# A change to a kernel

A Trainium2 kernel in raw Bass. Each change is traced through the code before it is run; then its result is given, and at the end why.

## The inputs

From the reference program:

~~~python
kernel_name = 'mk_seq_preln_d1_jaxref_r8_afb540'
_drawn_inputs = setup_inputs
def setup_inputs(seed: int=0):
    np.random.seed(seed)
    _w = jnp.asarray
    def _L0_attn_setup():
        import jax, jax.numpy as jnp
        import numpy as np
        DIM = 128
        HEADS = 16
        HEAD_DIM = 64
        key = jax.random.key(seed)
        ks = jax.random.split(key, 6)
        inner = HEADS * HEAD_DIM
        s = 0.02
        return {'x': jax.random.normal(ks[0], (2, 256, DIM), dtype=jnp.float32), 'Wq': jax.random.normal(ks[1], (DIM, inner), dtype=jnp.float32) * s, 'Wk': jax.random.normal(ks[2], (DIM, inner), dtype=jnp.float32) * s, 'Wv': jax.random.normal(ks[3], (DIM, inner), dtype=jnp.float32) * s, 'Wo': jax.random.normal(ks[4], (inner, DIM), dtype=jnp.float32) * s, 'bo': jax.random.normal(ks[5], (DIM,), dtype=jnp.float32) * s}
    _L0_attn_in = _L0_attn_setup()
    def _L0_ffn_setup():
        import jax, jax.numpy as jnp
        import numpy as np
        B, S, D_IN, D_OUT = (16, 512, 128, 128)
        ACT_BITS = 8
        QB = float(2 ** (ACT_BITS - 1) - 1)
        key = jax.random.key(seed)
        k1, k2, k3 = jax.random.split(key, 3)
        x = jax.random.normal(k1, (B, S, D_IN), dtype=jnp.float32)
        ternary_weight = jax.random.randint(k2, (D_OUT, D_IN), 0, 3, dtype=jnp.int32)
        bias = jax.random.normal(k3, (D_OUT,), dtype=jnp.float32)
        act_scale = (jnp.max(jnp.abs(x)) / QB).astype(jnp.float32)
        return {'x': x, 'ternary_weight': ternary_weight, 'bias': bias, 'act_scale': act_scale}
    _L0_ffn_in = _L0_ffn_setup()
    _d = {'L0_attn_x': _L0_attn_in['x'], 'L0_attn_Wq': _L0_attn_in['Wq'], 'L0_attn_Wk': _L0_attn_in['Wk'], 'L0_attn_Wv': _L0_attn_in['Wv'], 'L0_attn_Wo': _L0_attn_in['Wo'], 'L0_attn_bo': _L0_attn_in['bo'], 'L0_ffn_ternary_weight': _L0_ffn_in['ternary_weight'], 'L0_ffn_bias': _L0_ffn_in['bias'], 'L0_ffn_act_scale': _L0_ffn_in['act_scale']}
    _x0 = _d['L0_attn_x']
    _d['L0_attn_x'] = jax.random.normal(jax.random.fold_in(jax.random.key(seed), 1), (1, 2048, 128), dtype=_x0.dtype)
    del _x0
    return _d
def setup_inputs(seed=0):
    import zlib
    import numpy as np
    out = dict(_drawn_inputs(seed))
    spreads = {}
    factors = {'L0_attn_Wq': 8.0,
     'L0_attn_Wk': 8.0,
     'L0_attn_Wv': 4.546,
     'L0_attn_Wo': 4.562,
     'L0_attn_bo': 3.103}
    for name, (base, spread) in spreads.items():
        noise = np.random.default_rng([zlib.crc32(name.encode()), seed]).standard_normal(out[name].shape)
        drawn = base * np.exp(spread * noise) if base else spread * noise
        out[name] = jnp.asarray(drawn.astype(out[name].dtype))
    for name, factor in factors.items():
        out[name] = (out[name] * factor).astype(out[name].dtype)
    return out
~~~

## The kernel

This version passes the check below. Parts that the changes do not touch are left out, as marked.

~~~python
from contextlib import ExitStack
import numpy as np
import concourse.bass as bass
from concourse import mybir
F32 = mybir.dt.float32
F32R = mybir.dt.float32r
BF16 = mybir.dt.bfloat16
I32 = mybir.dt.int32
ALU = mybir.AluOpType
ACT = mybir.ActivationFunctionType
AX = mybir.AxisListType
P = 128
SEQ, DIM = 2048, 128
HEADS, HEAD = 16, 64
PAIRS = HEADS // 2
BLOCK = 512
BLOCKS = SEQ // BLOCK
TILES = SEQ // P
# ... lines 19 to 25 stand in the diff
MASKED = -1e30
LOWEST = -3e38
SCALE = 1.0 / 8.0
EPS = 1e-5
QB = 127.0
ROUND = 1.5 * 2.0 ** 23
HI, LO = 0, 1
A, B = 0, 1
UNIT = [(b, j) for b in range(BLOCKS) for j in range(PER_BLOCK * (b + 1))]
ITEM = [(b, h, r, ch) for b in range(BLOCKS) for h in (A, B) for r in range(PER_BLOCK) for ch in range(b + 1)]
UNIT0 = [UNIT.index((b, 0)) for b in range(BLOCKS)]
# ... lines 37 to 50 stand in the diff
    def __add__(self, n):
        return Pair(self.off + n, self.i)
    @property
    def parity(self):
        return self.off % 2
# ... lines 56 to 61 stand in the diff
    def count(self, per_pair, c):
        least = per_pair * self.off + c
        if self.i is None:
            return least if least > 0 else None
        assert least > 0, (per_pair, self.off, c)
        return self.i * (2 * per_pair) + least
def wait(eng, sem, value):
    if value is not None:
        eng.wait_ge(sem, value)
def at_step(pair, s):
    return (pair + 1, s - UNITS) if s >= UNITS else (pair, s)
def events_at(pair, s):
    now, u = at_step(pair, s)
    if u in EVENTS:
# ... lines 76 to 81 stand in the diff
    found = []
    for k in (2 * u + AHEAD, 2 * u + AHEAD + 1):
        of, k = (now + 1, k - ITEMS) if k >= ITEMS else (now, k)
# ... lines 85 to 89 left out
def build(nc, x, wq, wk, wv, wo, bo, tw, fbias, ascale, out):
    with ExitStack() as ctx:
        def sb(name, shape, dt=F32):
            return ctx.enter_context(nc.sbuf_tensor(name, shape, dt))
        def ps(name, shape):
            return ctx.enter_context(nc.psum_tensor(name, shape, F32))
        def sem(name):
            return ctx.enter_context(nc.semaphore(name))
        x_sb = sb("x_sb", [P, TILES, DIM])
        xn = sb("xn", [P, TILES, DIM])
        xT = [sb(f"xT_{n}", [P, SEQ], F32R) for n in ("hi", "lo")]
# ... lines 101 to 104 left out
        ky = [[sb(f"ky_{i}{h}", [P, SEQ], F32R) for h in "ab"] for i in range(2)]
        qx = [[sb(f"qx_{i}{h}", [P, SEQ], F32R) for h in "ab"] for i in range(2)]
        qy = [[sb(f"qy_{i}{h}", [P, BLOCK], F32R) for h in "ab"] for i in range(2)]
        v_sb = [sb(f"v_{i}", [P, TILES, 2 * HEAD]) for i in range(2)]
        probs = [sb(f"probs_{i}", [P, 2, BLOCK]) for i in range(RING)]
        acc = [sb(f"acc_{i}", [P, 2, BLOCK]) for i in range(2)]
        part_max = sb("part_max", [P, BLOCKS, 2 * PER_BLOCK, BLOCKS + 1])
        row_max = [sb(f"row_max_{i}", [P, 2 * PER_BLOCK]) for i in range(2)]
        shift = [sb(f"shift_{i}", [2 * PER_BLOCK, P], F32R) for i in range(2)]
# ... lines 114 to 119 stand in the diff
        ident_b = sb("ident_b", [P, P], BF16)
        mask_kq = sb("mask_kq", [P, P], BF16)
        mask_qk = sb("mask_qk", [P, P])
        ones = sb("ones", [P, HEAD])
        stats = sb("stats", [P, TILES, 6])
        mean_var = sb("mean_var", [P, TILES, 2])
        root = sb("root", [P, TILES])
        inv = sb("inv", [P, TILES])
        fix = sb("fix", [P, TILES])
        eps = sb("eps", [P, 1])
        bo_sb = sb("bo_sb", [P, 1])
        fbias_sb = sb("fbias_sb", [P, DIM])
        scale_sb = sb("scale_sb", [P, 1])
        tw_i = sb("tw_i", [P, P], I32)
        tw_f = sb("tw_f", [P, P])
        twT = sb("twT", [P, P])
        st_ps = [ps(f"st_{i}", [P, 2, BLOCK]) for i in range(2)]
        max_ps = [ps(f"max_{i}", [P, BLOCK]) for i in range(2)]
        o_ps = ps("o_ps", [P, BLOCK])
        misc = ps("misc", [P, BLOCK])
        x_in = [sem(f"x_in{c}") for c in range(BLOCKS)]
        small_in = sem("small_in")
# ... lines 142 to 145 left out
        consts = sem("consts")
        dconsts = sem("dconsts")
        chain = sem("chain")
        root_done = sem("root_done")
        xn_done = sem("xn_done")
# ... lines 151 to 156 stand in the diff
        k_twice = [sem(f"k_twice{c}") for c in range(BLOCKS)]
        qy_in = [sem(f"qy_in{i}") for i in range(2)]
        max_made = sem("max_made")
        max_taken = sem("max_taken")
        row_max_done = sem("row_max_done")
        scores_done = sem("scores_done")
        probs_done = sem("probs_done")
        values_done = sem("values_done")
        acc_dve = sem("acc_dve")
# ... lines 166 to 184 stand in the diff
        QY_DMAS = 16 * (2 + 2 * PER_BLOCK)
        def acc_ready(eng, pair, b):
# ... lines 187 to 195 left out
                wait(eng, acc_pool, pair.count(ACC_POOL_PAIR, ACC_POOL0[b] + max(j, 1)))
        def unit_before(pair, u, n):
# ... lines 198 to 227 stand in the diff
                for n, w in enumerate((wq, wk, wv)):
                    sp.dma_start(w_raw[:, n, :], w.rearrange("k (n c) -> k n c", c=P)[:, pair.index, :]
# ... lines 230 to 260 left out
            sp.dma_start(bo_sb[:, :], bo.rearrange("(p o) -> p o", o=1)).then_inc(small_in, 16)
            sp.dma_start(fbias_sb[:, :], fbias.rearrange("(o d) -> o d", o=1).to_broadcast((P, DIM))).then_inc(small_in, 16)
# ... lines 263 to 279 stand in the diff
                            load_wo(of)
                            if (of + 1).exists:
                                load_qkv(of + 1)
                    elif kind == "shift" and not (arg == 1):
# ... lines 284 to 295 stand in the diff
            def project(kind, pair, c):
                n = "qkv".index(kind)
                at = slice(BLOCK * c, BLOCK * (c + 1))
# ... lines 299 to 304 left out
            def project_v(pair, n):
                for half in range(2):
# ... lines 307 to 310 left out
                    mm = pe.matmul(to, xT[LO][:, at], w, start=False, stop=True, skip_group_check=True)
                mm.then_inc(filled["v"], 1)
# ... lines 313 to 319 stand in the diff
                elif kind == "shift":
                    wait(pe, row_max_done, pair.count(BLOCKS, arg + 1))
                    pe.transpose(misc[0:2 * PER_BLOCK, 0:P], row_max[arg % 2][:, :], ident[:, :]
                                 ).then_inc(filled["shift"], 1)
                elif kind == "sum":
                    acc_ready(pe, pair, arg)
                    pe.matmul(misc[0:HEAD, :], ones[:, :], acc[arg % 2][:, A, :], start=True, stop=True)
                    pe.matmul(misc[HEAD:P, :], ones[:, :], acc[arg % 2][:, B, :], start=True, stop=True
                              ).then_inc(filled["sum"], 1)
                elif kind == "out":
                    wait(pe, o_scaled, pair.count(BLOCKS, arg + 1))
                    if arg == 0:
# ... lines 332 to 337 stand in the diff
            def item(pair, k):
                b, h, r, ch = ITEM[k]
                if h == A and r == 0 and ch == 0:
                    wait(pe, drained["q"], pair.count(BLOCKS, b + 1))
# ... lines 342 to 347 left out
            def scores(pair, u):
# ... lines 349 to 356 left out
                for h in (A, B):
# ... lines 358 to 365 left out
                    mm = pe.matmul(to[:, c0:BLOCK], ky[pair.parity][h][:, keys], qy[b % 2][h][:, c0:BLOCK],
                                   start=False, stop=True, skip_group_check=True)
                mm.then_inc(scores_done, 1)
# ... lines 369 to 375 stand in the diff
                last = j == PER_BLOCK * (b + 1) - 1
                for h in (A, B):
                    mm = pe.matmul(o_ps[HEAD * h:HEAD * (h + 1), c0:BLOCK],
                                   v_sb[pair.parity][:, j, HEAD * h:HEAD * (h + 1)],
                                   probs[u % RING][:, h, c0:BLOCK], start=(j == 0), stop=last,
# ... lines 381 to 435 stand in the diff
                at = slice(BLOCK * arg, BLOCK * (arg + 1))
                if kind in ("k", "q"):
                    wait(act, filled[kind], pair.count(BLOCKS, arg + 1))
                    to = (kx if kind == "k" else qx)[pair.parity]
                    act.copy(to[A][0:HEAD, at], misc[0:HEAD, :])
                    act.copy(to[B][HEAD:P, at], misc[HEAD:P, :]).then_inc(hi_done[kind], 1)
                elif kind == "v":
                    wait(act, filled["v"], pair.count(TILES // 2, arg + 1))
                    act.copy(v_sb[pair.parity][:, 2 * arg:2 * arg + 2, :],
                             misc.rearrange("p (t s c) -> p t s c", t=2, s=2)[:, :, HI, :]).then_inc(hi_done["v"], 1)
                elif kind == "shift":
# ... lines 447 to 452 stand in the diff
                wait(act, scores_done, pair.count(UNITS, u + 1))
                wait(act, values_done, pair.count(UNITS, u + 1 - RING))
                of, v = unit_before(pair, u, RING)
# ... lines 456 to 458 left out
                               scale=SCALE).then_inc(probs_done, 1)
            def copy_out(pair, b):
# ... lines 461 to 498 stand in the diff
                at = slice(BLOCK * arg, BLOCK * (arg + 1))
                if kind in ("k", "q"):
# ... lines 501 to 507 left out
                elif kind == "v":
                    wait(dve, hi_done["v"], pair.count(TILES // 2, arg + 1))
                    v = v_sb[pair.parity][:, 2 * arg:2 * arg + 2, :]
                    dve.tensor_tensor(v, misc.rearrange("p (t s c) -> p t s c", t=2, s=2)[:, :, LO, :], v, ALU.add
# ... lines 512 to 525 stand in the diff
                wait(dve, max_made, pair.count(ITEMS, k + 1))
                if ch < b:
# ... lines 528 to 543 left out
            def add_up(pair, u):
                b, j = UNIT[u]
                c0 = first_column(b, j)
                wait(dve, probs_done, pair.count(UNITS, u + 1))
                if j == 0:
                    wait(dve, filled["sum"], pair.count(BLOCKS, -1))
                    dve.tensor_copy(acc[0][:, :, :], probs[u % RING][:, :, :]).then_inc(acc_dve, 1)
                else:
                    wait(dve, acc_dve, pair.count(PER_BLOCK, j))
                    dve.tensor_tensor(acc[0][:, :, c0:BLOCK], acc[0][:, :, c0:BLOCK], probs[u % RING][:, :, c0:BLOCK],
                                      ALU.add).then_inc(acc_dve, 1)
            def split_weights(pair):
                wait(dve, wraw_in, pair.count(48, 48))
                wait(dve, filled["q"], pair.count(BLOCKS, 0))
                wait(dve, filled["v"], pair.count(TILES // 2, 0))
                dve.tensor_copy(w_split[:, :, HI, :], w_raw[:, :, :]).then_inc(w_hi, 1)
# ... lines 560 to 565 stand in the diff
                ins.then_inc(chain, 1)
                dve.wait_ge(chain, steps[0])
            def invert_roots(ts):
                var = mean_var[:, ts, 1]
                link(dve.reciprocal(inv[:, ts], root[:, ts]))
                link(dve.tensor_scalar(fix[:, ts], var, EPS, None, ALU.add))
                link(dve.tensor_tensor(fix[:, ts], fix[:, ts], inv[:, ts], ALU.mult))
# ... lines 573 to 701 stand in the diff
                    return
                c0 = first_column(b, j)
# ... lines 704 to 706 left out
                if j == 1:
                    wait(pool, filled["sum"], pair.count(BLOCKS, b - 1))
                    pool.tensor_tensor(to[:, :, :], probs[(u - 1) % RING][:, :, :], probs[u % RING][:, :, :],
                                       ALU.add).then_inc(acc_pool, 1)
                else:
# ... lines 712 to 717 stand in the diff
                    add_up(now, u)
            all_steps(pool, step)
# ... lines 720 to 735 left out
~~~

## The check

Each version is built for the chip and then run in the instruction-level simulator with its race detector on. The run must end, and the outputs must be finite and agree with the reference within bounds. A version can fail by a data race, a semaphore race, a deadlock, NaN or inf, wrong values, a read of memory that it has not written, or a refusal by the build. The simulator fills memory that was never written with NaN and refuses most reads of bytes that still belong to an earlier tile. The race detector takes semaphore waits and drains, with what follows from them, as order. Queue order serves between TensorE's matmuls and transposes, except in the row-tile case below; on another engine it does not order a compute instruction's write after an earlier compute instruction's read, whatever the distance. It also counts as data races, when nothing orders them, two engines on one PSUM bank and 32-partition quadrant, reads included; two matmuls from different row tiles of one tiling mode into one bank and quadrant; and two Pool instructions in which different Q7 cores both read or both write the same 16 partitions, the cores being counted from each operand's start partition. A wait on an engine's compute instruction covers its earlier compute instructions. Most reads of SBUF or PSUM bytes last written under another tensor's name are refused, padding included.

## Change 1, to the kernel above

~~~diff
--- before.py
+++ after.py
@@ -19,7 +19,7 @@
 PER_BLOCK = BLOCK // P
 UNITS = sum(PER_BLOCK * (b + 1) for b in range(BLOCKS))
 ITEMS = 2 * UNITS
-AHEAD = 40
+AHEAD = 44
 RING = 5
 FIRST = 8
 SMALLEST_N = 256
@@ -37,14 +37,35 @@
 ITEM_END = [max(k for k, it in enumerate(ITEM) if it[0] == b) + 1 for b in range(BLOCKS)]
 EVENTS = {
     2: ("sum", -1, 3), 5: ("out", -1, 3), 6: ("sum", 0, 0), 7: ("shift", 0, 2), 9: ("out", 0, 0),
-    14: ("sum", 0, 1), 17: ("out", 0, 1), 21: ("shift", 0, 3), 26: ("sum", 0, 2), 29: ("out", 0, 2),
-    25: ("shift", 1, 0), 33: ("shift", 1, 1),
-    8: ("k", 1, 0), 10: ("q", 1, 0), 12: ("k", 1, 1), 13: ("q", 1, 1), 16: ("k", 1, 2), 18: ("q", 1, 2),
-    20: ("k", 1, 3), 22: ("q", 1, 3),
-    19: ("v", 1, 0), 23: ("v", 1, 1), 24: ("v", 1, 2), 28: ("v", 1, 3), 30: ("v", 1, 4), 31: ("v", 1, 5),
+    14: ("sum", 0, 1), 17: ("out", 0, 1), 19: ("shift", 0, 3), 26: ("sum", 0, 2), 29: ("out", 0, 2),
+    25: ("shift", 1, 0), 31: ("shift", 1, 1),
+    8: ("k", 1, 0), 10: ("q", 1, 0), 11: ("k", 1, 1), 13: ("q", 1, 1), 16: ("k", 1, 2), 18: ("q", 1, 2),
+    22: ("k", 1, 3), 24: ("q", 1, 3),
+    15: ("v", 1, 0), 20: ("v", 1, 1), 23: ("v", 1, 2), 27: ("v", 1, 3), 28: ("v", 1, 4), 30: ("v", 1, 5),
     32: ("v", 1, 6), 34: ("v", 1, 7),
 }
-PER_PAIR = {"k": BLOCKS, "q": BLOCKS, "v": TILES // 2, "shift": BLOCKS, "sum": BLOCKS, "out": BLOCKS}
+LAST_EVENTS = {
+    20: ("yturn", 0, 0), 23: ("qturn", 0, 0), 24: ("prod", 0, 0),
+    25: ("yturn", 0, 1), 28: ("qturn", 0, 1), 30: ("prod", 0, 1),
+    31: ("yturn", 0, 2), 34: ("qturn", 0, 2), 35: ("prod", 0, 2),
+    46: ("yturn", 0, 3), 47: ("qturn", 0, 3), 48: ("prod", 0, 3),
+}
+PER_PAIR = {"k": BLOCKS, "q": BLOCKS, "v": TILES // 2, "shift": BLOCKS, "sum": BLOCKS, "out": BLOCKS,
+            "yturn": 0, "qturn": 0, "prod": 0}
+EVENT_KINDS = tuple(PER_PAIR)
+BEFORE = [
+    ("ln", 0), ("turn", 0), ("ln", 1), ("k", 0), ("end", "k", 0), ("q", 0), ("turn", 1), ("end", "q", 0),
+    ("items", 0, 4), ("v", 0), ("items", 4, 8), ("end", "v", 0), ("shift", 0), ("v", 1), ("ln", 2),
+    ("end", "v", 1), ("turn", 2), ("k", 1), ("ln", 3), ("end", "k", 1), ("turn", 3), ("q", 1), ("end", "q", 1),
+    ("unit", 0), ("items", 8, 12), ("k", 2), ("items", 12, 16), ("end", "k", 2),
+    ("unit", 1), ("q", 2), ("items", 16, 20), ("end", "q", 2),
+    ("unit", 2), ("v", 2), ("items", 20, 24), ("end", "v", 2), ("shift", 1), ("v", 3),
+    ("unit", 3), ("items", 24, 28), ("end", "v", 3), ("k", 3), ("items", 28, 32), ("end", "k", 3), ("q", 3),
+    ("unit", 4), ("items", 32, 36), ("end", "q", 3), ("v", 4), ("items", 36, 40), ("end", "v", 4),
+    ("unit", 5), ("v", 5), ("items", 40, 44), ("end", "v", 5), ("v", 6), ("items", 44, 48), ("end", "v", 6),
+    ("unit", 6), ("v", 7), ("items", 48, 54), ("end", "v", 7), ("sum", 0), ("items", 54, 57), ("end", "sum", 0),
+    ("unit", 7), ("items", 57, 60), ("shift", 2),
+]
 class Pair:
     def __init__(self, off, i=None):
         self.off, self.i = off, i
@@ -56,6 +77,9 @@
     @property
     def exists(self):
         return self.off >= 0 and (self.i is not None or self.off < PAIRS)
+    @property
+    def is_last(self):
+        return self.i is None and self.off == PAIRS - 1
     @property
     def index(self):
         return self.off if self.i is None else self.i * 2 + self.off
@@ -76,6 +100,9 @@
         kind, rel, arg = EVENTS[u]
         if (now + rel).exists:
             return [(kind, now + rel, arg)]
+    if pair.is_last and s in LAST_EVENTS:
+        kind, rel, arg = LAST_EVENTS[s]
+        return [(kind, pair, arg)]
     return []
 def items_at(pair, s):
     now, u = at_step(pair, s)
@@ -114,6 +141,7 @@
         junk = [sb(f"junk_{i}", [P, P]) for i in range(2)]
         o_raw = sb("o_raw", [P, BLOCK])
         o_norm = sb("o_norm", [P, BLOCK])
+        rec = sb("rec", [P, BLOCK // 32])
         recip = sb("recip", [P, BLOCK])
         yT = sb("yT", [P, SEQ])
         ident = sb("ident", [P, P])
@@ -151,6 +179,10 @@
         xt_turned = sem("xt_turned")
         xhi_done = sem("xhi_done")
         xlo_done = sem("xlo_done")
+        var_done = sem("var_done")
+        rec_done = sem("rec_done")
+        spread_done = sem("spread_done")
+        quant_done = sem("quant_done")
         filled = {k: sem(f"filled_{k}") for k in PER_PAIR}
         drained = {k: sem(f"drained_{k}") for k in PER_PAIR}
         hi_done = {k: sem(f"{k}_hi_done") for k in "kqv"}
@@ -166,19 +198,16 @@
         acc_pool = sem("acc_pool")
         o_copied = sem("o_copied")
         o_scaled = sem("o_scaled")
-        tail_pe = sem("tail_pe")
-        tail_act = sem("tail_act")
-        tail_pool = sem("tail_pool")
-        tail_dve = sem("tail_dve")
+        twt_turned = sem("twt_turned")
+        twt_done = sem("twt_done")
+        tw_done = sem("tw_done")
         out_done = sem("out_done")
         pool_chain = sem("pool_chain")
         scale_used = sb("scale_used", [P, 1])
         carrier = sb("carrier", [P, 1])
+        unclipped, clipped, quant, quantT = (
+            v_sb[0].rearrange("p t c -> p (t c)")[:, BLOCK * n:BLOCK * (n + 1)] for n in range(4))
         per_scale = sb("per_scale", [P, 1])
-        CHAIN_VAR = [3 + 8 * c + 2 for c in range(BLOCKS)]
-        TAIL_STEPS = 13
-        TAIL_DVE_Y, TAIL_DVE_VAR, TAIL_DVE_Q, TAIL_DVE_OUT = (
-            [TAIL_STEPS * b + n for b in range(BLOCKS)] for n in (1, 4, 11, 13))
         ACC_POOL = [PER_BLOCK * (b + 1) - 1 if b else 0 for b in range(BLOCKS)]
         ACC_POOL0 = [sum(ACC_POOL[:b]) for b in range(BLOCKS)]
         ACC_POOL_PAIR = sum(ACC_POOL)
@@ -198,30 +227,23 @@
             return (pair, u - n) if u >= n else (pair + -1, u - n + UNITS)
         def prev_event(pair, s):
             for t in range(s - 1, s - 1 - UNITS, -1):
-                if pair.i is None and pair.off == 0 and t < 0:
-                    return ("shift", pair, 1)
                 got = events_at(pair, t) if t >= 0 else events_at(pair + -1, t + UNITS)
                 if got:
                     return got[0]
+        def before_prev(n):
+            for e in reversed(BEFORE[:n]):
+                if e[0] in EVENT_KINDS:
+                    return e[0], Pair(0), e[1]
         block = ctx.enter_context(nc.Block())
-        V2 = TILES // 2
-        PROLOGUE = ([("k", 0), ("q", 0), ("items", 0, ITEM_END[0]), ("v", 0), ("v", 1), ("shift", 0),
-                     ("k", 1), ("q", 1), ("items", ITEM_END[0], ITEM_END[1]), ("k", 2), ("q", 2), ("k", 3), ("q", 3)]
-                    + [("v", n) for n in range(2, V2)] + [("items", ITEM_END[1], AHEAD), ("shift", 1)])
-        def prologue_prev(n):
-            for e in reversed(PROLOGUE[:n]):
-                if e[0] != "items":
-                    return e[0], Pair(0), e[1]
         def all_steps(eng, step):
-            for s in range(FIRST):
-                step(Pair(0), s)
             with eng.Fori(0, PAIRS // 2 - 1) as i:
                 for off in range(2):
                     for s in range(FIRST, FIRST + UNITS):
                         step(Pair(off, i), s)
-            for off in (PAIRS - 2, PAIRS - 1):
-                for s in range(FIRST, FIRST + UNITS):
-                    step(Pair(off), s)
+            for s in range(FIRST, FIRST + UNITS):
+                step(Pair(PAIRS - 2), s)
+            for s in range(FIRST, max(LAST_EVENTS) + 2):
+                step(Pair(PAIRS - 1), s)
         @block.sync
         def _(sp):
             def load_qkv(pair):
@@ -263,17 +285,21 @@
             sp.dma_start(scale_sb[:, :], ascale.to_broadcast((P, 1))).then_inc(small_in, 16)
             sp.dma_start(tw_i[:, :], tw).then_inc(small_in, 16)
             load_wo(Pair(0))
-            sp.wait_ge(dconsts, 1)
-            for e in PROLOGUE:
+            for e in BEFORE:
                 if e[0] == "k":
                     double_k(Pair(0), e[1])
                     if e[1] == 0:
                         load_qkv(Pair(1))
                 elif e[0] == "shift":
+                    sp.wait_ge(consts, 3)
                     fill_qy(Pair(0), e[1])
             def step(pair, s):
                 now, u = at_step(pair, s)
                 for kind, of, arg in events_at(pair, s):
+                    if kind == "prod":
+                        sp.wait_ge(drained["prod"], arg + 1)
+                        ts = slice(PER_BLOCK * arg, PER_BLOCK * (arg + 1))
+                        sp.dma_start(out_dram[:, ts, :], xn[:, ts, :]).then_inc(out_done, 16)
                     if kind == "k":
                         double_k(of, arg)
                         if arg == 0:
@@ -284,12 +310,8 @@
                         fill_qy(of, arg)
                 if u == 0 and now.exists and not (now.i is None and now.off == 0):
                     fill_qy(now, 1)
+            out_dram = out.rearrange("o (t p) d -> p (o t) d", p=P)
             all_steps(sp, step)
-            out_dram = out.rearrange("o (t p) d -> p (o t) d", p=P)
-            for b in range(BLOCKS):
-                ts = slice(PER_BLOCK * b, PER_BLOCK * (b + 1))
-                sp.wait_ge(tail_dve, TAIL_DVE_OUT[b])
-                sp.dma_start(out_dram[:, ts, :], xn[:, ts, :]).then_inc(out_done, 16)
             sp.wait_ge(out_done, 16 * BLOCKS)
         @block.tensor
         def _(pe):
@@ -313,7 +335,7 @@
             def event(kind, pair, arg, before):
                 if before:
                     wait(pe, drained[before[0]], before[1].count(PER_PAIR[before[0]], before[2] + 1))
-                if kind in "kq":
+                if kind in ("k", "q"):
                     project(kind, pair, arg)
                 elif kind == "v":
                     project_v(pair, arg)
@@ -332,6 +354,23 @@
                         wait(pe, wo_in[pair.parity], wo_loads(pair))
                     pe.matmul(misc[:, :], wo_sb[pair.parity][:, :], o_norm[:, :], start=True, stop=True
                               ).then_inc(filled["out"], 1)
+                elif kind == "yturn":
+                    pe.wait_ge(drained["out"], BLOCKS * (PAIRS - 1) + arg + 1)
+                    for r in range(PER_BLOCK):
+                        mm = pe.transpose(misc[:, P * r:P * (r + 1)],
+                                          yT[:, BLOCK * arg + P * r:BLOCK * arg + P * (r + 1)], ident[:, :])
+                    mm.then_inc(filled[kind], 1)
+                elif kind == "qturn":
+                    pe.wait_ge(quant_done, arg + 1)
+                    for r in range(PER_BLOCK):
+                        mm = pe.transpose(misc[:, P * r:P * (r + 1)], quant[:, P * r:P * (r + 1)], ident[:, :])
+                    mm.then_inc(filled[kind], 1)
+                elif kind == "prod":
+                    pe.wait_ge(twt_done, 1)
+                    for r in range(PER_BLOCK):
+                        mm = pe.matmul(misc[:, P * r:P * (r + 1)], quantT[:, P * r:P * (r + 1)], twT[:, :],
+                                       start=True, stop=True, skip_group_check=True)
+                    mm.then_inc(filled[kind], 1)
             def wo_loads(pair):
                 n = pair.off // 2 + 1
                 return 16 * n if pair.i is None else pair.i * 16 + 16 * n
@@ -369,7 +408,7 @@
             def values(pair, u):
                 b, j = UNIT[u]
                 if j == 0:
-                    wait(pe, drained["v"], pair.count(TILES // 2, TILES // 2))
+                    wait(pe, drained["v"], pair.count(TILES // 2, PER_BLOCK // 2 * (b + 1)))
                     wait(pe, o_copied, pair.count(BLOCKS, b))
                 wait(pe, probs_done, pair.count(UNITS, u + 1))
                 c0 = first_column(b, j)
@@ -381,55 +420,47 @@
                                    skip_group_check=True)
                 mm.then_inc(values_done, 1)
             pe.wait_ge(consts, 1)
-            for c in range(BLOCKS):
-                pe.wait_ge(xn_done, c + 1)
-                for r in range(PER_BLOCK):
-                    mm = pe.transpose(st_ps[c // 2][:, c % 2, P * r:P * (r + 1)], xn[:, PER_BLOCK * c + r, :],
-                                      ident[:, :])
-                mm.then_inc(xt_turned, 1)
-            pe.wait_ge(tail_pool, 1)
-            pe.transpose(max_ps[0][:, 0:P], tw_f[:, :], ident[:, :]).then_inc(tail_pe, 1)
-            pe.wait_ge(tail_act, 1)
-            pe.wait_ge(dconsts, 1)
-            pe.wait_ge(consts, 2)
-            for n, e in enumerate(PROLOGUE):
-                if e[0] == "items":
+            for n, e in enumerate(BEFORE):
+                if e[0] == "turn":
+                    c = e[1]
+                    pe.wait_ge(xn_done, c + 1)
+                    for r in range(PER_BLOCK):
+                        mm = pe.transpose(st_ps[c // 2][:, c % 2, P * r:P * (r + 1)], xn[:, PER_BLOCK * c + r, :],
+                                          ident[:, :])
+                    mm.then_inc(xt_turned, 1)
+                elif e[0] == "items":
                     for k in range(e[1], e[2]):
                         item(Pair(0), k)
-                else:
-                    if e[0] in "kq":
-                        pe.wait_ge(xlo_done, e[1] + 1)
-                    elif e[0] == "v":
-                        pe.wait_ge(xlo_done, e[1] // 2 + 1)
-                    event(e[0], Pair(0), e[1], prologue_prev(n))
+                elif e[0] == "unit":
+                    if e[1] == 0:
+                        pe.wait_ge(consts, 3)
+                        pe.wait_ge(xlo_done, BLOCKS)
+                    scores(Pair(0), e[1])
+                    if e[1]:
+                        values(Pair(0), e[1] - 1)
+                elif e[0] in EVENT_KINDS:
+                    if e[0] in ("k", "q", "v"):
+                        pe.wait_ge(xlo_done, e[1] + 1 if e[0] != "v" else e[1] // 2 + 1)
+                    if e == ("sum", 0):
+                        pe.wait_ge(dconsts, 1)
+                    event(e[0], Pair(0), e[1], before_prev(n))
+                if e == ("turn", 3):
+                    pe.wait_ge(tw_done, 1)
+                    pe.wait_ge(max_taken, ITEM_END[0])
+                    pe.transpose(max_ps[0][:, 0:P], tw_f[:, :], ident[:, :]).then_inc(twt_turned, 1)
+                    pe.wait_ge(twt_done, 1)
             def step(pair, s):
                 now, u = at_step(pair, s)
                 if now.exists:
                     scores(now, u)
                 for of, k in items_at(pair, s):
                     item(of, k)
-                for kind, of, arg in events_at(pair, s):
-                    event(kind, of, arg, prev_event(pair, s))
                 of, v = unit_before(now, u, 1)
                 if of.exists and (now.exists or u == 0):
                     values(of, v)
+                for kind, of, arg in events_at(pair, s):
+                    event(kind, of, arg, prev_event(pair, s))
             all_steps(pe, step)
-            for b in range(BLOCKS):
-                pe.wait_ge(tail_dve, TAIL_DVE_Y[b])
-                for r in range(PER_BLOCK):
-                    mm = pe.transpose(st_ps[0][:, 0, P * r:P * (r + 1)] if b % 2 == 0 else st_ps[0][:, 1, P * r:P * (r + 1)],
-                                      yT[:, BLOCK * b + P * r:BLOCK * b + P * (r + 1)], ident[:, :])
-                mm.then_inc(tail_pe, 1)
-                pe.wait_ge(tail_dve, TAIL_DVE_Q[b])
-                for r in range(PER_BLOCK):
-                    mm = pe.transpose(st_ps[1][:, b % 2, P * r:P * (r + 1)], probs[b % 2][:, 0, P * r:P * (r + 1)],
-                                      ident[:, :])
-                mm.then_inc(tail_pe, 1)
-                pe.wait_ge(tail_act, 1 + 2 * b + 2)
-                for r in range(PER_BLOCK):
-                    mm = pe.matmul(max_ps[b % 2][:, P * r:P * (r + 1)], probs[2 + b % 2][:, 0, P * r:P * (r + 1)],
-                                   twT[:, :], start=True, stop=True, skip_group_check=True)
-                mm.then_inc(tail_pe, 1)
         @block.scalar
         def _(act):
             def event(kind, pair, arg):
@@ -447,6 +478,15 @@
                     wait(act, qy_in[arg % 2], pair.count(2 * QY_DMAS, (arg // 2) * QY_DMAS))
                     wait(act, filled["shift"], pair.count(BLOCKS, arg + 1))
                     act.mul(shift[arg % 2][:, :], misc[0:2 * PER_BLOCK, 0:P], -1.0).then_inc(drained["shift"], 1)
+                elif kind == "yturn":
+                    take_root(arg, BLOCKS + arg + 1)
+                elif kind == "qturn":
+                    act.wait_ge(filled["qturn"], arg + 1)
+                    act.copy(quantT[:, :], misc[:, :]).then_inc(drained["qturn"], 1)
+            def take_root(c, n):
+                ts = slice(PER_BLOCK * c, PER_BLOCK * (c + 1))
+                act.wait_ge(var_done, n)
+                act.activation(root[:, ts], mean_var[:, ts, 1], ACT.Sqrt, bias=eps[:, :]).then_inc(root_done, 1)
             def exp(pair, u):
                 b, j = UNIT[u]
                 c0 = first_column(b, j)
@@ -461,38 +501,34 @@
                 wait(act, values_done, pair.count(UNITS, UNIT0[b] + PER_BLOCK * (b + 1)))
                 wait(act, o_scaled, pair.count(BLOCKS, b))
                 act.copy(o_raw[:, :], o_ps[:, :]).then_inc(o_copied, 1)
-            act.wait_ge(dconsts, 1)
-            for c in range(BLOCKS):
-                act.wait_ge(chain, CHAIN_VAR[c])
-                act.activation(root[:, PER_BLOCK * c:PER_BLOCK * (c + 1)],
-                               mean_var[:, PER_BLOCK * c:PER_BLOCK * (c + 1), 1], ACT.Sqrt, bias=eps[:, :]
-                               ).then_inc(root_done, 1)
-            for c in range(BLOCKS):
-                act.wait_ge(xt_turned, c + 1)
-                act.copy(xT[HI][:, BLOCK * c:BLOCK * (c + 1)], st_ps[c // 2][:, c % 2, :]).then_inc(xhi_done, 1)
-            act.wait_ge(tail_pe, 1)
-            act.copy(twT[:, :], max_ps[0][:, 0:P]).then_inc(tail_act, 1)
-            for e in PROLOGUE:
-                if e[0] != "items":
-                    event(e[0], Pair(0), e[1])
-            def step(pair, s):
-                now, u = at_step(pair, s)
+            def unit(now, u):
                 for b in range(BLOCKS):
                     of = now if b < BLOCKS - 1 else now + -1
                     if u == (UNIT0[b] + PER_BLOCK * (b + 1) + 1) % UNITS and of.exists:
                         copy_out(of, b)
                 if now.exists:
                     exp(now, u)
+            act.wait_ge(dconsts, 1)
+            for e in BEFORE:
+                if e[0] == "ln":
+                    take_root(e[1], e[1] + 1)
+                elif e[0] == "turn":
+                    c = e[1]
+                    act.wait_ge(xt_turned, c + 1)
+                    act.copy(xT[HI][:, BLOCK * c:BLOCK * (c + 1)], st_ps[c // 2][:, c % 2, :]).then_inc(xhi_done, 1)
+                elif e[0] == "unit":
+                    unit(Pair(0), e[1])
+                elif e[0] in EVENT_KINDS:
+                    event(e[0], Pair(0), e[1])
+                if e == ("turn", 3):
+                    act.wait_ge(twt_turned, 1)
+                    act.copy(twT[:, :], max_ps[0][:, 0:P]).then_inc(twt_done, 1)
+            def step(pair, s):
+                now, u = at_step(pair, s)
+                unit(now, u)
                 for kind, of, arg in events_at(pair, s):
                     event(kind, of, arg)
             all_steps(act, step)
-            for b in range(BLOCKS):
-                act.wait_ge(tail_dve, TAIL_DVE_VAR[b])
-                act.activation(root[:, PER_BLOCK * b:PER_BLOCK * (b + 1)],
-                               mean_var[:, PER_BLOCK * b:PER_BLOCK * (b + 1), 1], ACT.Sqrt, bias=eps[:, :]
-                               ).then_inc(tail_act, 1)
-                act.wait_ge(tail_pe, 1 + 3 * b + 2)
-                act.copy(probs[2 + b % 2][:, 0, :], st_ps[1][:, b % 2, :]).then_inc(tail_act, 1)
         @block.vector
         def _(dve):
             def event(kind, pair, arg):
@@ -512,14 +548,30 @@
                                       ).then_inc(drained["v"], 1)
                 elif kind == "sum":
                     wait(dve, filled["sum"], pair.count(BLOCKS, arg + 1))
-                    dve.reciprocal(recip[:, :], misc[:, :]).then_inc(drained["sum"], 1)
+                    dve.transpose(recip[:, :], misc[:, :]).then_inc(drained["sum"], 1)
                     wait(dve, drained["sum"], pair.count(BLOCKS, arg + 1))
+                    dve.reciprocal(rec[:, :], recip[:, 0:BLOCK:32]).then_inc(rec_done, 1)
+                    wait(dve, rec_done, pair.count(BLOCKS, arg + 1))
+                    dve.transpose(recip[:, :], rec[:, :].rearrange("p (s o) -> p s o", o=1).to_broadcast(
+                        (P, BLOCK // 32, 32))).then_inc(spread_done, 1)
+                    wait(dve, spread_done, pair.count(BLOCKS, arg + 1))
                     wait(dve, o_copied, pair.count(BLOCKS, arg + 1))
                     wait(dve, filled["out"], pair.count(BLOCKS, arg))
                     dve.tensor_tensor(o_norm[:, :], o_raw[:, :], recip[:, :], ALU.mult).then_inc(o_scaled, 1)
                 elif kind == "out":
                     wait(dve, filled["out"], pair.count(BLOCKS, arg + 1))
-                    dve.tensor_tensor(yT[:, at], misc[:, :], yT[:, at], ALU.add).then_inc(drained["out"], 1)
+                    if pair.is_last:
+                        dve.scalar_tensor_tensor(out=yT[:, at], in0=misc[:, :], scalar=bo_sb[:, :], in1=yT[:, at],
+                                                 op0=ALU.add, op1=ALU.add).then_inc(drained["out"], 1)
+                    else:
+                        dve.tensor_tensor(yT[:, at], misc[:, :], yT[:, at], ALU.add).then_inc(drained["out"], 1)
+                elif kind == "yturn":
+                    quantise(arg)
+                elif kind == "prod":
+                    ts = slice(PER_BLOCK * arg, PER_BLOCK * (arg + 1))
+                    dve.wait_ge(filled["prod"], arg + 1)
+                    dve.tensor_tensor(xn[:, ts, :], misc.rearrange("p (t d) -> p t d", d=DIM), x_sb[:, ts, :],
+                                      ALU.add).then_inc(drained["prod"], 1)
             def item(pair, k):
                 b, h, r, ch = ITEM[k]
                 row = PER_BLOCK * h + r
@@ -560,6 +612,11 @@
                 wait(dve, w_hi, pair.count(1, 1))
                 dve.tensor_tensor(w_split[:, :, LO, :], w_raw[:, :, :], w_split[:, :, HI, :].bitcast(F32),
                                    ALU.subtract).then_inc(w_done, 1)
+            def unit(now, u):
+                if now.exists and 1 <= u <= PER_BLOCK:
+                    add_up(now, u - 1)
+                if u == FIRST - 1 and (now + 1).exists and now.exists:
+                    split_weights(now + 1)
             steps = [0]
             def link(ins):
                 steps[0] += 1
@@ -573,129 +630,110 @@
                 link(dve.tensor_tensor(fix[:, ts], fix[:, ts], root[:, ts], ALU.add))
                 link(dve.tensor_scalar(fix[:, ts], fix[:, ts], 0.5, None, ALU.mult))
                 link(dve.reciprocal(inv[:, ts], fix[:, ts]))
+            def norm(c, n):
+                ts = range(PER_BLOCK * c, PER_BLOCK * (c + 1))
+                for t in ts:
+                    ins = dve.bn_stats(stats[:, t, :], x_sb[:, t, :])
+                link(ins)
+                for t in ts:
+                    ins = dve.bn_aggr(mean_var[:, t, :], stats[:, t, :])
+                ins.then_inc(var_done, 1)
+                dve.wait_ge(var_done, n)
+                dve.wait_ge(root_done, n)
+                invert_roots(slice(ts.start, ts.stop))
+                for t in ts:
+                    ins = dve.tensor_scalar(xn[:, t, :], x_sb[:, t, :], mean_var[:, t, 0:1], inv[:, t:t + 1],
+                                            ALU.subtract, ALU.mult)
+                return ins
+            def quantise(b):
+                ts = slice(PER_BLOCK * b, PER_BLOCK * (b + 1))
+                x2 = x_sb[:, ts, :]
+                dve.wait_ge(filled["yturn"], b + 1)
+                dve.tensor_tensor(x2, misc.rearrange("p (t d) -> p t d", d=DIM), x2, ALU.add
+                                  ).then_inc(drained["yturn"], 1)
+                dve.wait_ge(drained["yturn"], b + 1)
+                link(norm(b, BLOCKS + b + 1))
+                xq = xn[:, ts, :].rearrange("p t d -> p (t d)")
+                link(dve.tensor_scalar(xq, xq, per_scale[:, :], ROUND, ALU.mult, ALU.add))
+                dve.tensor_scalar(unclipped[:, :], xq, ROUND, scale_used[:, :], ALU.subtract, ALU.mult)
+                link(dve.tensor_scalar(clipped[:, :], xq, ROUND, QB, ALU.subtract, ALU.min))
+                number = unclipped[:, :].bitcast(I32)
+                link(dve.tensor_tensor(number, unclipped[:, :], unclipped[:, :], ALU.is_equal))
+                link(dve.tensor_scalar(clipped[:, :], clipped[:, :], -QB, scale_used[:, :], ALU.max, ALU.mult))
+                dve.wait_ge(filled["qturn"], b) if b else None
+                dve.memset(quant[:, :], 0.0)
+                link(dve.tensor_scalar(clipped[:, :], clipped[:, :], 1e4, -1e4, ALU.min, ALU.max))
+                dve.copy_predicated(quant[:, :], number, clipped[:, :]).then_inc(quant_done, 1)
+                bias = fbias_sb[:, :].rearrange("p (o d) -> p o d", o=1).to_broadcast((P, PER_BLOCK, DIM))
+                link(dve.tensor_tensor(x2, x2, bias, ALU.add))
             dve.memset(eps[:, :], EPS)
             dve.memset(ones[:, :], 1.0)
-            dve.memset(part_max[:, :, :, :], LOWEST)
-            for i in range(2):
-                dve.memset(qy[i][A][HEAD:P, :].bitcast(F32), 0.0)
-                dve.memset(qy[i][B][0:HEAD, :].bitcast(F32), 0.0)
-                dve.memset(ky[i][A][HEAD:P, :].bitcast(F32), 0.0)
-                dve.memset(ky[i][B][0:HEAD, :].bitcast(F32), 0.0)
-            link(dve.memset(yT[:, :], 0.0))
-            for i in range(2):
-                dve.memset(ky[i][A][HEAD:HEAD + 1, :].bitcast(F32), 1.0)
-                link(dve.memset(ky[i][B][0:1, :].bitcast(F32), 1.0))
+            link(dve.memset(part_max[:, :, :, :], LOWEST))
             dve.memset(carrier[:, :], 0.0).then_inc(dconsts, 1)
-            for c in range(BLOCKS):
-                dve.wait_ge(x_in[c], 16)
-                for t in range(PER_BLOCK * c, PER_BLOCK * (c + 1)):
-                    ins = dve.bn_stats(stats[:, t, :], x_sb[:, t, :])
-                link(ins)
-                for t in range(PER_BLOCK * c, PER_BLOCK * (c + 1)):
-                    ins = dve.bn_aggr(mean_var[:, t, :], stats[:, t, :])
-                link(ins)
-                assert steps[0] == CHAIN_VAR[c]
-                dve.wait_ge(root_done, c + 1)
-                invert_roots(slice(PER_BLOCK * c, PER_BLOCK * (c + 1)))
-                for t in range(PER_BLOCK * c, PER_BLOCK * (c + 1)):
-                    ins = dve.tensor_scalar(xn[:, t, :], x_sb[:, t, :], mean_var[:, t, 0:1], inv[:, t:t + 1],
-                                            ALU.subtract, ALU.mult)
-                ins.then_inc(xn_done, 1)
-            for c in range(BLOCKS):
-                dve.wait_ge(xhi_done, c + 1)
-                at = slice(BLOCK * c, BLOCK * (c + 1))
-                dve.tensor_tensor(xT[LO][:, at], st_ps[c // 2][:, c % 2, :], xT[HI][:, at].bitcast(F32), ALU.subtract
-                                  ).then_inc(xlo_done, 1)
-            split_weights(Pair(0))
-            dve.wait_ge(consts, 2)
-            for e in PROLOGUE:
-                if e[0] == "items":
+            for e in BEFORE:
+                if e[0] == "ln":
+                    dve.wait_ge(x_in[e[1]], 16)
+                    norm(e[1], e[1] + 1).then_inc(xn_done, 1)
+                    if e[1] == 0:
+                        split_weights(Pair(0))
+                elif e[0] == "turn":
+                    at = slice(BLOCK * e[1], BLOCK * (e[1] + 1))
+                    dve.wait_ge(xhi_done, e[1] + 1)
+                    dve.tensor_tensor(xT[LO][:, at], st_ps[e[1] // 2][:, e[1] % 2, :], xT[HI][:, at].bitcast(F32),
+                                      ALU.subtract).then_inc(xlo_done, 1)
+                elif e[0] == "items":
+                    dve.wait_ge(consts, 2)
                     for k in range(e[1], e[2]):
                         item(Pair(0), k)
-                else:
-                    event(e[0], Pair(0), e[1])
+                elif e[0] == "end":
+                    event(e[1], Pair(0), e[2])
+                elif e[0] == "unit":
+                    unit(Pair(0), e[1])
+            dve.wait_ge(small_in, 16 * 4)
+            dve.wait_ge(tw_done, 1)
+            link(dve.reciprocal(per_scale[:, :], scale_used[:, :]))
             def step(pair, s):
                 now, u = at_step(pair, s)
+                if s > FIRST:
+                    for kind, of, arg in events_at(pair, s - 1):
+                        event(kind, of, arg)
                 for of, k in items_at(pair, s):
                     item(of, k)
-                for kind, of, arg in events_at(pair, s):
-                    event(kind, of, arg)
-                if now.exists and 1 <= u <= PER_BLOCK:
-                    add_up(now, u - 1)
-                if u == PER_BLOCK + 1 and (now + 1).exists:
-                    split_weights(now + 1)
+                unit(now, u)
             all_steps(dve, step)
-            did = [0]
-            def tail(ins):
-                did[0] += 1
-                ins.then_inc(tail_dve, 1)
-                return did[0]
-            def tail_link(ins):
-                dve.wait_ge(tail_dve, tail(ins))
-            dve.wait_ge(small_in, 16 * 4)
-            dve.wait_ge(tail_pool, 1)
-            link(dve.reciprocal(per_scale[:, :], scale_used[:, :]))
-            dve.wait_ge(drained["out"], BLOCKS * PAIRS)
-            for b in range(BLOCKS):
-                ts = slice(PER_BLOCK * b, PER_BLOCK * (b + 1))
-                at = slice(BLOCK * b, BLOCK * (b + 1))
-                x2 = x_sb[:, ts, :]
-                tail_link(dve.tensor_scalar(yT[:, at], yT[:, at], bo_sb[:, :], None, ALU.add))
-                assert did[0] == TAIL_DVE_Y[b]
-                dve.wait_ge(tail_pe, 1 + 3 * b + 1)
-                tail_link(dve.tensor_tensor(x2, st_ps[0][:, b % 2, :].rearrange("p (t d) -> p t d", d=DIM), x2, ALU.add))
-                for t in range(ts.start, ts.stop):
-                    ins = dve.bn_stats(stats[:, t, :], x_sb[:, t, :])
-                tail_link(ins)
-                for t in range(ts.start, ts.stop):
-                    ins = dve.bn_aggr(mean_var[:, t, :], stats[:, t, :])
-                tail_link(ins)
-                assert did[0] == TAIL_DVE_VAR[b]
-                dve.wait_ge(tail_act, 1 + 2 * b + 1)
-                invert_roots(ts)
-                for t in range(ts.start, ts.stop):
-                    ins = dve.tensor_scalar(xn[:, t, :], x_sb[:, t, :], mean_var[:, t, 0:1], inv[:, t:t + 1],
-                                            ALU.subtract, ALU.mult)
-                tail_link(ins)
-                xq = xn[:, ts, :].rearrange("p t d -> p (t d)")
-                free = probs[4][:, 0, :]
-                whole = probs[4][:, 1, :]
-                dq = probs[b % 2][:, 0, :]
-                ok = o_raw[:, :].bitcast(I32)
-                tail_link(dve.tensor_scalar(xq, xq, per_scale[:, :], ROUND, ALU.mult, ALU.add))
-                dve.tensor_scalar(free, xq, ROUND, scale_used[:, :], ALU.subtract, ALU.mult)
-                tail_link(dve.tensor_scalar(whole, xq, ROUND, QB, ALU.subtract, ALU.min))
-                tail_link(dve.tensor_tensor(ok, free, free, ALU.is_equal))
-                tail_link(dve.tensor_scalar(whole, whole, -QB, scale_used[:, :], ALU.max, ALU.mult))
-                dve.memset(dq, 0.0)
-                tail_link(dve.tensor_scalar(whole, whole, 1e4, -1e4, ALU.min, ALU.max))
-                tail_link(dve.copy_predicated(dq, ok, whole))
-                assert did[0] == TAIL_DVE_Q[b]
-                bias = fbias_sb[:, :].rearrange("p (o d) -> p o d", o=1).to_broadcast((P, PER_BLOCK, DIM))
-                tail_link(dve.tensor_tensor(x2, x2, bias, ALU.add))
-                dve.wait_ge(tail_pe, 1 + 3 * b + 3)
-                tail(dve.tensor_tensor(xn[:, ts, :], max_ps[b % 2][:, :].rearrange("p (t d) -> p t d", d=DIM), x2, ALU.add))
-                assert did[0] == TAIL_DVE_OUT[b]
         @block.gpsimd
         def _(pool):
-            pool.memset(ident[:, :], 0.0).then_inc(pool_chain, 1)
-            pool.wait_ge(pool_chain, 1)
+            did = [0]
+            def link(ins):
+                did[0] += 1
+                ins.then_inc(pool_chain, 1)
+                pool.wait_ge(pool_chain, did[0])
+            link(pool.memset(ident[:, :], 0.0))
             pool.affine_select(out=ident[:, :], in_=ident[:, :], compare_op=ALU.not_equal, fill=1.0, base=0,
                                pattern=[[-1, P]], channel_multiplier=1).then_inc(consts, 1)
             pool.wait_ge(consts, 1)
-            pool.tensor_copy(ident_b[:, :], ident[:, :])
-            pool.memset(mask_kq[:, :], 0.0)
-            pool.memset(mask_qk[:, :], 0.0).then_inc(pool_chain, 1)
-            pool.wait_ge(pool_chain, 2)
-            pool.affine_select(out=mask_kq[:, :], in_=mask_kq[:, :], compare_op=ALU.is_ge, fill=MASKED, base=0,
-                               pattern=[[1, P]], channel_multiplier=-1)
+            link(pool.tensor_copy(ident_b[:, :], ident[:, :]))
+            link(pool.memset(mask_kq[:, :], 0.0))
+            link(pool.memset(mask_qk[:, :], 0.0))
+            link(pool.affine_select(out=mask_kq[:, :], in_=mask_kq[:, :], compare_op=ALU.is_ge, fill=MASKED, base=0,
+                                    pattern=[[1, P]], channel_multiplier=-1))
             pool.affine_select(out=mask_qk[:, :], in_=mask_qk[:, :], compare_op=ALU.is_ge, fill=MASKED, base=0,
                                pattern=[[-1, P]], channel_multiplier=1).then_inc(consts, 1)
+            pool.wait_ge(consts, 2)
             pool.wait_ge(small_in, 16 * 4)
-            pool.tensor_scalar(scale_used[:, :], scale_sb[:, :], 1e-5, None, ALU.max)
-            pool.tensor_copy(tw_f[:, :], tw_i[:, :]).then_inc(pool_chain, 1)
-            pool.wait_ge(pool_chain, 3)
-            pool.tensor_scalar(tw_f[:, :], tw_f[:, :], -1.0, None, ALU.add).then_inc(tail_pool, 1)
+            link(pool.tensor_scalar(scale_used[:, :], scale_sb[:, :], 1e-5, None, ALU.max))
+            link(pool.tensor_copy(tw_f[:, :], tw_i[:, :]))
+            pool.tensor_scalar(tw_f[:, :], tw_f[:, :], -1.0, None, ALU.add).then_inc(tw_done, 1)
+            pool.wait_ge(tw_done, 1)
+            for i in range(2):
+                for t in (ky[i], qy[i]):
+                    link(pool.memset(t[A][HEAD:P, :].bitcast(F32), 0.0))
+                    link(pool.memset(t[B][0:HEAD, :].bitcast(F32), 0.0))
+            for i in range(2):
+                link(pool.memset(ky[i][A][HEAD:HEAD + 1, :].bitcast(F32), 1.0))
+                link(pool.memset(ky[i][B][0:1, :].bitcast(F32), 1.0))
+            pool.memset(yT[:, :], 0.0).then_inc(consts, 1)
+            pool.wait_ge(consts, 3)
             def add_up(pair, u):
                 b, j = UNIT[u]
                 if b == 0 or j == 0:
@@ -712,6 +750,9 @@
                     wait(pool, acc_pool, pair.count(ACC_POOL_PAIR, n - 1))
                     pool.tensor_tensor(to[:, :, c0:BLOCK], to[:, :, c0:BLOCK], probs[u % RING][:, :, c0:BLOCK],
                                        ALU.add).then_inc(acc_pool, 1)
+            for e in BEFORE:
+                if e[0] == "unit":
+                    add_up(Pair(0), e[1])
             def step(pair, s):
                 now, u = at_step(pair, s)
                 if now.exists:
~~~

### Trace

1. Hunks in order.
- `AHEAD` 40 to 44: items move two steps earlier.
- `EVENTS` retimed; new `LAST_EVENTS`, `BEFORE`, `PER_PAIR` kinds; `is_last`; `events_at` tail.
- New `rec`, sems `var_done`, `rec_done`, `spread_done`, `quant_done`, `twt_*`, `tw_done`; `unclipped/clipped/quant/quantT` alias `v_sb[0]`.
- `all_steps` drops steps 0..7; the last pair runs to s=49.
- SP: `consts` 3 before `fill_qy`, output DMA at "prod".
- PE: yturn/qturn/prod in `misc`; new `drained["v"]` count; prologue from `BEFORE`; values before events.
- ACT: `take_root`, `unit`, `twT` copy.
- DVE: transposed reciprocal, `quantise`, events run one step late.
- Pool: linked chain, takes the `ky`/`qy`/`yT` memsets, prologue `add_up`.

2. Item coverage. UNITS = 4+8+12+16 = 40, ITEMS = 80, ITEM_END = [8, 24, 48, 80]. The first step s=8 takes items 2·8+44 = 60, 61; `BEFORE` covers 0..59. Step u=17 takes 78, 79; u=18 takes the next pair's items 0, 1. No gap. Shifts: (0,3) at 19 follows item 79; (1,0) at 25 follows item 7 (u=21); (1,1) at 31 follows item 23 (u=29); (0,2) at 7 follows item 47 (u=1). Next-pair block-1 items start at u=22, after k1 (11) and q1 (13); block 2 at u=30, after 16 and 18; block 3 at u=2, after 22 and 24. The k waits of `item` are in lines left out.

3. Event slots. `EVENTS` occupies 2,5-11,13-20,22-32,34. For the last pair, slots 20, 23, 24, 25, 28, 30, 31, 34 are rel=1, which does not exist, so `LAST_EVENTS` takes them; 35 is free. At s=46, u=6 ("sum",0,0) has now=Pair(8), absent; 47 and 48 likewise. yturn 0 at 20 follows out0 at 9, yturn 2 at 31 follows out2 at 29, yturn 3 at 46 follows out3 at 45. Wait `4·7+arg+1` = 29..32 matches the 32 "out" drains. With per_pair 0, `count` gives arg+1.

4. DVE one step late. `if s > FIRST` handles s−1 for s = 9..47, so events 8..46 of each pair. Which step handles event s=47, that is u=7 of the next pair? None: the next pair's s=8 skips it. That event is ("shift",0,2). The printed DVE `event` has branches k/q, v, sum, out, yturn, prod and none for shift; ACT does `act.mul(shift...).then_inc(drained["shift"], 1)`. Nothing is lost. For the last pair s reaches 49, so prod 3 at 48 is drained.

5. Deadlock from lateness? PE event at s waits the drain of the previous event, done by DVE at the head of its step ≤ s, before that step's items, or for shift and qturn by ACT in its own earlier step. PE's items at s need earlier `max_taken`, which DVE gave in step s−1. No cycle. "out" b waits `o_scaled`, which needs `o_copied`: copy_out(0) at u=5, sum0 at 6, out0 at 9; copy_out(1) at 13, sum1 at 14; copy_out(2) at 25, sum2 at 26; copy_out(3) at u=1, sum3 at 2. Values(now,0) at s=41 waits `o_copied` from ACT's unit u=1, which needs only values of unit 39 and the previous `o_scaled`.

6. Prologue PSUM, bank `st_ps[0]`. Turn 0 writes `st_ps[0][:,0]`, turn 1 writes `[:,1]`; each half is 512·4 = 2 KiB, a separate bank. DVE reads after `xhi_done`, so ACT and DVE do not overlap. First scores wait `xlo_done` 4, which covers all four turns.

7. `max_ps[0]` for `twT`. PE at turn 3 waits `max_taken` 8 (items 0..7 taken; DVE did them earlier in `BEFORE`), transposes, then `pe.wait_ge(twt_done, 1)` before items 8.. reuse the bank. Closed both ways.

8. `misc` in the prologue. `before_prev` skips "end", "turn", "unit", so each event waits the previous drain. ("shift",0) waits drained v 1, and DVE's ("end","v",0) follows items 4..8, which PE issued before. ("shift",2) waits drained sum 1; s=8's k(1,0) has `prev_event` t=7 = shift(0,2), count 3. ("sum",0) needs DVE's add_up(3), done at unit 4. Its end needs `o_copied` 1 from ACT's unit 5, needing values_done 4: PE runs values(3) at unit 4. Values(4) at unit 5 waits drained v 4 (v3 ended before k3) and `o_copied` 1. Does ACT reach unit 5? Its earlier events are q3 and v4, both issued by PE before unit 5, and `unit` runs copy_out before exp. It does.

9. Memsets moved to Pool: who orders them against other writers of `ky`, `qy`? `double_k(Pair(0), 0)` now issues before any `consts` 3 wait, where `sp.wait_ge(dconsts, 1)` used to precede it. Its body is left out. Pool writes `ky[A][64:128]` and `ky[B][0:64]`, with the ones row at `ky[A][64]` and `ky[B][0]`; the old code never rewrote those constants, so data copies must go to the opposite halves or the constants would already have been destroyed. Readers: PE scores wait `consts` 3; `fill_qy` waits `consts` 3; `yT` first read at out0, behind PE's `consts` 3 wait through `filled["out"]`. Every Pool instruction is linked, which orders the Q7 cores.

10. DVE same-engine hazards in "sum". `dve.transpose(recip, misc)` overwrites `recip` read by the previous `o_norm` multiply. Is it ordered? DVE's earlier "out" event waited `filled["out"]`, and PE waited `o_scaled` for that. Out b always precedes sum b+1 (9<14, 17<26, 29<42, 45<46), and the "out" at 45 is handled at s=46, sum at 47. `rec` write follows the last `spread_done` wait. Values: sums are equal over each head's 64 partitions, so after the 32×32 transpose `recip[32q+i, 32s+j]` = sum of column 32s+i; column stride 32 gives `rec[p,s]`; the broadcast transpose restores column 32s+i. The Trainium skill, "VectorE: DVE Perf Modes", states that this transpose works in 32×32 blocks; on a PSUM or broadcast source the Trainium skill does not say.

11. `quantise` aliasing `v_sb[0]`. Last pair 7 uses `v_sb[1]`; pair 6's values ended at s=8, before yturn's `filled` increment. Same tensor name. `memset(quant)` waits `filled["qturn"]` b. `unclipped`/`clipped` rewritten in block b+1: prior read by `copy_predicated`, covered by the following linked bias add. `quantT` rewrite waits `filled["qturn"]`, issued after prod b on PE. `number` is written in place over `unclipped`, after the link on `clipped` covers the first write; the old code had the I32 output too. `xn` at prod: last DVE reads are covered by links. `link` counts: prologue and last pair sit outside `Fori`; the loop uses no `link`.

12. `var_done`/`root_done` run 1..8 in order; `root` rewrite follows `var_done`, which covers earlier DVE reads. `mean_var` tiles are per block. `split_weights` at u=7 waits the same counts; k(1,0) at 8 follows. `bo` is added once, in the last pair's "out", after the `small_in` wait. PE's mask operands: the `consts` 2 wait left PE, but scores wait 3; whether `item` uses masks on PE is in lines left out, and `mask_qk` suits the DVE side that waits 2. `rec` adds 64 bytes.

13. Weighing. No traced count disagrees and no cycle forms. Remaining risk lies in the new DVE transposes at build and in unseen waits under the tighter prologue. The riskiest new access is the `tw_f` transpose into `max_ps[0]`, closed by `pe.wait_ge(max_taken, ITEM_END[0])` and `pe.wait_ge(twt_done, 1)`. The forecast is a pass.

Verdict before the run: it passes the check (chance of passing: 57 in 100).

### Result

The version passed the check.

## Why change 1 passed

A near version failed with a data race:

~~~text
RaceCondition: Serialization hazard (Pool instruction with Q7 core 4 writing SBUF partitions 64-79 then Pool instruction with Q7 core 0 writing SBUF partitions 64-79): the earlier instruction is Pool instruction #15 and engine Pool is only synchronized with Pool instructions through #14 when the current instruction issues; two Q7 cores both reading, or both writing, the same 16 SBUF partitions at the same time can corrupt data and hang the Pool engine (seen on trn2 hardware). Make the Pool engine wait for the earlier instruction's completion before it issues the current one.
Earlier instruction:
[cut]
~~~

From that version to this one:

~~~diff
--- before.py
+++ after.py
@@ -704,33 +704,35 @@
         @block.gpsimd
         def _(pool):
-            pool.memset(ident[:, :], 0.0).then_inc(pool_chain, 1)
-            pool.wait_ge(pool_chain, 1)
+            did = [0]
+            def link(ins):
+                did[0] += 1
+                ins.then_inc(pool_chain, 1)
+                pool.wait_ge(pool_chain, did[0])
+            link(pool.memset(ident[:, :], 0.0))
             pool.affine_select(out=ident[:, :], in_=ident[:, :], compare_op=ALU.not_equal, fill=1.0, base=0,
                                pattern=[[-1, P]], channel_multiplier=1).then_inc(consts, 1)
             pool.wait_ge(consts, 1)
-            pool.tensor_copy(ident_b[:, :], ident[:, :])
-            pool.memset(mask_kq[:, :], 0.0)
-            pool.memset(mask_qk[:, :], 0.0).then_inc(pool_chain, 1)
-            pool.wait_ge(pool_chain, 2)
-            pool.affine_select(out=mask_kq[:, :], in_=mask_kq[:, :], compare_op=ALU.is_ge, fill=MASKED, base=0,
-                               pattern=[[1, P]], channel_multiplier=-1)
+            link(pool.tensor_copy(ident_b[:, :], ident[:, :]))
+            link(pool.memset(mask_kq[:, :], 0.0))
+            link(pool.memset(mask_qk[:, :], 0.0))
+            link(pool.affine_select(out=mask_kq[:, :], in_=mask_kq[:, :], compare_op=ALU.is_ge, fill=MASKED, base=0,
+                                    pattern=[[1, P]], channel_multiplier=-1))
             pool.affine_select(out=mask_qk[:, :], in_=mask_qk[:, :], compare_op=ALU.is_ge, fill=MASKED, base=0,
                                pattern=[[-1, P]], channel_multiplier=1).then_inc(consts, 1)
+            pool.wait_ge(consts, 2)
             pool.wait_ge(small_in, 16 * 4)
-            pool.tensor_scalar(scale_used[:, :], scale_sb[:, :], 1e-5, None, ALU.max)
-            pool.tensor_copy(tw_f[:, :], tw_i[:, :]).then_inc(pool_chain, 1)
-            pool.wait_ge(pool_chain, 3)
+            link(pool.tensor_scalar(scale_used[:, :], scale_sb[:, :], 1e-5, None, ALU.max))
+            link(pool.tensor_copy(tw_f[:, :], tw_i[:, :]))
             pool.tensor_scalar(tw_f[:, :], tw_f[:, :], -1.0, None, ALU.add).then_inc(tw_done, 1)
+            pool.wait_ge(tw_done, 1)
             for i in range(2):
-                pool.memset(ky[i][A][HEAD:P, :].bitcast(F32), 0.0)
-                pool.memset(ky[i][B][0:HEAD, :].bitcast(F32), 0.0)
-                pool.memset(qy[i][A][HEAD:P, :].bitcast(F32), 0.0)
-                pool.memset(qy[i][B][0:HEAD, :].bitcast(F32), 0.0)
-            pool.memset(yT[:, :], 0.0).then_inc(pool_chain, 1)
-            pool.wait_ge(pool_chain, 4)
+                for t in (ky[i], qy[i]):
+                    link(pool.memset(t[A][HEAD:P, :].bitcast(F32), 0.0))
+                    link(pool.memset(t[B][0:HEAD, :].bitcast(F32), 0.0))
             for i in range(2):
-                pool.memset(ky[i][A][HEAD:HEAD + 1, :].bitcast(F32), 1.0)
-                last = pool.memset(ky[i][B][0:1, :].bitcast(F32), 1.0)
-            last.then_inc(consts, 1)
+                link(pool.memset(ky[i][A][HEAD:HEAD + 1, :].bitcast(F32), 1.0))
+                link(pool.memset(ky[i][B][0:1, :].bitcast(F32), 1.0))
+            pool.memset(yT[:, :], 0.0).then_inc(consts, 1)
+            pool.wait_ge(consts, 3)
             def add_up(pair, u):
                 b, j = UNIT[u]
~~~

The most exposed place is the set of constant memsets that the change moves from VectorE to Pool. They start at different partitions: `t[A][HEAD:P, :]` at 64, `t[B][0:HEAD, :]` at 0, and `yT[:, :]` over all 128. In a Pool compute instruction the Q7 cores are counted from the operand's start partition, so a memset starting at 64 gives partitions 64-79 to core 0, while a 128-partition write gives them to core 4. The rule comes from the message: two cores both writing the same 16 partitions can corrupt data and hang Pool. The pair below shows that the check applies it across different tensors. The Trainium skill, "GPSIMD Engine Reference", states that consecutive Pool instructions are no barrier between cores.

The near version issued these memsets with one Pool wait among them, after the `yT` memset. Its message shows core 4 then core 0 on partitions 64-79, the earlier being Pool instruction #15. Only one 128-partition write stands unwaited ahead of a write that starts at 64, which fixes the pair: `tensor_scalar(tw_f...).then_inc(tw_done, 1)`, which Pool did not wait for, and the first `memset(ky[i][A][HEAD:P, :])`. Here `pool.wait_ge(tw_done, 1)` closes that pair, `link` closes each following memset, and `pool.wait_ge(consts, 3)` follows the `yT` memset. Before the change these memsets ran on VectorE, where no Q7 cores are involved. This version on a chip: not run.

The trace in hindsight. Step 9 decided it with the linked Pool chain, without tracing the start partitions; step 13 ranked the `max_ps[0]` transpose as riskier. Step 9's "Every Pool instruction is linked" is loose: four of the setup instructions are closed by `consts` or `tw_done` waits instead, and the adds of `add_up` are not linked. Step 11's "pair 6's values ended at s=8" is false: `values` of unit 39 issues at s=40 of pair 6, where u=0. That is still ahead of the first yturn, so the conclusion stands. Steps 2, 9 and 12 rested on left-out lines. The result settles, for build and simulator only, the PSUM-source and broadcast-source `dve.transpose`.

To carry over. When memsets or other compute move onto Pool, list each operand's start partition: two Pool instructions whose operands start at different partitions and both read, or both write, the same 16 partitions need between them a Pool wait that covers the earlier one or an explicit Pool drain, even across different tensors.
